# A change to a kernel

A Trainium2 kernel in raw Bass. Each change is traced through the code before it is run; then its result is given, and at the end why.

## The inputs

From the reference program:

~~~python
kernel_name = 'mk_xattn_ffn_d1_seqx_r4_9fed02'
~~~

The reference program's inputs, by name, type and shape:

~~~text
x: float32 [2, 1024, 256]
ctx_1024: float32 [2, 77, 256]
L0_xattn_Wq: float32 [256, 512]
L0_xattn_Wk: float32 [256, 512]
L0_xattn_Wv: float32 [256, 512]
L0_xattn_Wo: float32 [512, 256]
L0_xattn_bo: float32 [256]
L0_ffn_Wg: float32 [16, 256]
L0_ffn_We_gate: float32 [16, 128, 256]
L0_ffn_We_up: float32 [16, 128, 256]
L0_ffn_We_down: float32 [16, 256, 128]
L0_ffn_Ws_gate: float32 [512, 256]
L0_ffn_Ws_up: float32 [512, 256]
L0_ffn_Ws_down: float32 [256, 512]
L0_ffn_Wsg: float32 [1, 256]
~~~

## The kernel

This version passes the check below. Parts that the changes do not touch are left out, as marked.

~~~python
from contextlib import ExitStack
import concourse.bass as bass
from concourse import mybir
ALU = mybir.AluOpType
ACT = mybir.ActivationFunctionType
AX = mybir.AxisListType.X
F32 = mybir.dt.float32
BF16 = mybir.dt.bfloat16
I32 = mybir.dt.int32
# ... lines 10 to 16 stand in the diff
MASKED = -3.0e38
def build(nc, x, ctx_t, wk, wv, wq_t, wo, bo, w_router, w_expert, w_shared_in, w_shared_out, out):
    B, N, D = x.shape
    KD = D // P
    INNER = wk.shape[1]
    PAIRS = INNER // P
    M = ctx_t.shape[1] // B
    H = 2 * PAIRS
    HM = H * M
    HALF = HM // 2
    HH = H // 2
    KEYS = [min(P, HM - c) for c in range(0, HM, P)]
    KC = len(KEYS)
    SCALE = float(INNER // H) ** -0.5
    TB = N // P
    T = B * TB
    E = w_expert.shape[0]
    EW = w_expert.shape[2]
    NR = w_router.shape[1]
    SJ = w_shared_out.shape[0] // P
    SHID = SJ * P
    G4 = 4
# ... lines 39 to 46 stand in the diff
        def psum(name, shape):
            return ctx.enter_context(nc.psum_tensor(name, shape, F32))
# ... lines 49 to 60 stand in the diff
        we_sb = sb("we_sb", [P, E, EW])
# ... lines 62 to 68 stand in the diff
        rstd1 = sb("rstd1", [P, T])
        newton1 = sb("newton1", [P, T])
# ... lines 71 to 78 left out
        xn2 = sb("xn2", [P, 2, D])
# ... lines 80 to 94 left out
        picked = sb("picked", [P, T, E], BF16)
        picked_t = sb("picked_t", [P, E], BF16)
# ... lines 97 to 102 stand in the diff
        counts = sb("counts", [P, E])
        ntiles = sb("ntiles", [P, E])
        base = sb("base", [P, E])
        base_end = sb("base_end", [P, E])
        base_row = sb("base_row", [P, E])
        past = sb("past", [1, ET, E])
        ewf = sb("ewf", [1, ET])
        expert_off = sb("expert_off", [1, ET], I32)
        posf = sb("posf", [P, 2, T])
        pos = sb("pos", [P, 2, T], U32)
# ... lines 113 to 117 left out
        quad = psum("quad", [P, 2, 2, BANK])
        turned = psum("turned", [P, 2, BANK])
        result = psum("result", [P, 2, BANK])
        turned_flat = turned[:, :, :].rearrange("p a n -> p (a n)")
        result_x = result[:, 0, 0:D]
        vt_sb = scratch[:, :].rearrange("p (j b c) -> p j b c", j=PAIRS, b=B)
        second = scratch[:, 0:T * D].rearrange("p (t d) -> p t d", t=T)
        g_sb = folded[:, 0:B * KD * HM].rearrange("p (b k n) -> p b k n", b=B, k=KD)
        vo_sb = folded[:, B * KD * HM:].rearrange("p (b c n) -> p b c n", b=B, c=KC)
        at = [0]
        def part(n, size):
# ... lines 129 to 161 stand in the diff
            return (turned if j < 2 else result)[:, j % 2, 0:B * M]
        def vo_ps(n):
# ... lines 164 to 181 stand in the diff
            sp.dma_start(ctx_sb[:, :, :], ctx_t.rearrange("(k p) m -> p k m", p=P)).then_inc(S["kv_w_in"], 16)
            sp.dma_start(wk_sb[:, :, :], wk.rearrange("(k p) n -> p k n", p=P)).then_inc(S["kv_w_in"], 16)
            sp.dma_start(wqt_sb[:, :, :], wq_t.rearrange("(j p) n -> p j n", p=P)).then_inc(S["wq_in"], 16)
            sp.dma_start(wv_sb[:, :, :], wv.rearrange("(k p) n -> p k n", p=P)).then_inc(S["wv_in"], 16)
            sp.dma_start(wo_sb[:, :, :], wo.rearrange("(j p) n -> p j n", p=P)).then_inc(S["wo_in"], 16)
# ... lines 187 to 221 stand in the diff
                b, tb = t // TB, t % TB
                sp.dma_start(out_rows[:, b, tb - 1:tb + 1, :], x_all[:, t - 1:t + 1, :]).then_inc(S["out_stored"], 16)
            sp.wait_ge(S["out_stored"], 16 * (T // 2))
        @block.gpsimd
        def _(pool):
            link = [0]
            def linked(ins):
                link[0] += 1
                ins.then_inc(S["pool_link"], 1)
# ... lines 231 to 244 stand in the diff
                for s in range(NEWTON):
                    pool.tensor_tensor(w, y, y, ALU.mult)
                    if s == 0:
                        pool.tensor_scalar(hv, v, -0.5, None, ALU.mult)
                    pool.drain()
                    pool.tensor_scalar(w, w, hv, 1.5, ALU.mult, ALU.add)
                    pool.drain()
                    last = pool.tensor_tensor(y, y, w, ALU.mult)
                    if s < NEWTON - 1:
                        pool.drain()
                last.then_inc(S["rstd2_set"], 1)
            def normalize(t, par):
                pool.wait_ge(S["recip_set"], t + 1)
# ... lines 258 to 274 stand in the diff
            for t in range(LOOP1, T + 1):
                step(t, t % 2, True)
            linked(pool.iota(rank_first[:, :], pattern=[[-1, E]], base=E, channel_multiplier=0,
                             allow_small_or_imprecise_dtypes=True))
            pool.iota(step_rows[:, :], pattern=[[P, T]], base=0, channel_multiplier=0,
                      allow_small_or_imprecise_dtypes=True).then_inc(S["consts_set"], 1)
            pool.iota(tile_no[:, :], pattern=[[1, ET]], base=0, channel_multiplier=0,
                      allow_small_or_imprecise_dtypes=True).then_inc(S["consts_set"], 1)
            linked(pool.memset(before[:, :, :], 1.0))
            linked(pool.memset(earlier[:, :], 1.0))
            pool.memset(ones[:, :], 1.0).then_inc(S["consts_set"], 1)
            pool.affine_select(out=before[:, :, :], in_=before[:, :, :], compare_op=ALU.is_gt, fill=0.0, base=0,
                               pattern=[[1, E], [-1, E]], channel_multiplier=0).then_inc(S["consts_set"], 1)
            pool.affine_select(out=earlier[:, :], in_=earlier[:, :], compare_op=ALU.is_gt, fill=0.0, base=0,
# ... lines 289 to 307 stand in the diff
            def kv_t(w, ps_of, ready):
                for j in range(PAIRS):
                    for k in range(KD):
                        last = mm(ps_of(j), w[:, k, j * P:(j + 1) * P], ctx_sb[:, k, :],
                                  start=(k == 0), stop=(k == KD - 1))
                    last.then_inc(ready, 1)
            def fold_q(n):
# ... lines 315 to 320 left out
                for j in range(PAIRS):
                    c = (j % 2) * 2 * M
                    last = mm(g_ps(n)[:, j // 2, c:c + 2 * M], wqt_sb[:, j, k * P:(k + 1) * P],
                              kt_sb[:, j, b, :, :].rearrange("p a m -> p (a m)"), start=True, stop=True)
                last.then_inc(S["g_in_ps"], 1)
            def fold_o(b):
                for c in range(KC):
                    n = b * KC + c
                    if n >= 2:
# ... lines 330 to 337 stand in the diff
                if not static or t >= 3:
                    pe.wait_ge(S["pt_set_dve"], t - 2)
                if static and 1 <= t < 3:
                    pe.wait_ge(S["xt_set"], t)
                for k in range(KD):
                    last = transpose(turned[:, 1, (k + 1) * P:(k + 2) * P], xn1[:, par, k * P:(k + 1) * P], ident[:, :])
                last.then_inc(S["xt_in_ps"], 1)
            def scores(t, par, static=False):
                pe.wait_ge(S["xt_set"], t + 1)
                if not static or t >= 2:
                    pe.wait_ge(S["shifted"], t - 1)
                for half in range(2):
                    for k in range(KD):
                        last = mm(quad[:, par, half, 0:HALF], xt[:, par, k, :],
                                  g_sb[:, t // TB, k, half * HALF:(half + 1) * HALF],
                                  start=(k == 0), stop=(k == KD - 1))
                last.then_inc(S["scores_in_ps"], 1)
            def turn_probs(t, par, static=False):
# ... lines 356 to 360 left out
                for c in range(KC):
                    last = transpose(turned_flat[0:KEYS[c], c * P:(c + 1) * P], probs[:, par, c * P:c * P + KEYS[c]], ident[:, :])
                last.then_inc(S["pt_in_ps"], 1)
            def attend(t, par, static=False):
# ... lines 365 to 368 left out
                for c in range(KC):
                    last = mm(result_x, pt_sb[0:KEYS[c], c, :], vo_sb[0:KEYS[c], t // TB, c, :],
                              start=(c == 0), stop=(c == KC - 1))
                last.then_inc(S["attn_in_ps"], 1)
            def turn_xn2(t, par, static=False):
                pe.wait_ge(S["xn2_set"], t + 1)
                if not static or t >= 1:
                    pe.wait_ge(S["xn2t_set"], t)
                for k in range(KD):
                    last = transpose(result[:, 1, k * P:(k + 1) * P], xn2[:, par, k * P:(k + 1) * P], ident[:, :])
                last.then_inc(S["xn2t_in_ps"], 1)
            pe.wait_ge(S["kv_w_in"], 32)
            kv_t(wk_sb, lambda j: quad[:, j // 2, j % 2, 0:B * M], S["kt_in_ps"])
            pe.wait_ge(S["wv_in"], 16)
            kv_t(wv_sb, vt_ps, S["vt_in_ps"])
            pe.wait_ge(S["wq_in"], 16)
# ... lines 385 to 390 left out
            turn_x(1, 1, True)
            pe.wait_ge(S["g_set_dve"], KD)
# ... lines 393 to 398 stand in the diff
            fold_q(3)
            pe.wait_ge(S["g_set_dve"], B * KD)
# ... lines 401 to 405 left out
            def step(t, par, static=False):
                turn_probs(t, par, static)
                if not static or t + 2 < T:
                    scores(t + 2, par, static)
# ... lines 410 to 422 stand in the diff
                pe.wait_ge(S["xn2t_set"], G4 * (g + 1))
                if g == 0:
                    pe.wait_ge(S["shifted"], T)
                if g >= 2:
                    pe.wait_ge(S["lt_set"], g - 1)
                for k in range(KD):
                    last = mm(quad[0:NR, 0, g % 2, :], wr_sb[:, k, :], x2t_all[:, k, g * GT:(g + 1) * GT],
                              start=(k == 0), stop=(k == KD - 1))
                last.then_inc(S["lt_in_ps"], 1)
            for g in range(T // G4):
                pe.wait_ge(S["lt_set"], g + 1)
                for t in range(G4 * g, G4 * (g + 1)):
                    last = transpose(turned[:, 0, t * SCORE_W:t * SCORE_W + NR], lt_sb[:, t * P:(t + 1) * P], ident[0:NR, 0:NR])
            last.then_inc(S["logits_in_ps"], 1)
            def shared_in(g):
                for j in range(SJ):
                    n = g * SJ + j
                    if n >= 2:
                        pe.wait_ge(S["hs_set"], n - 1)
                    for half, ready in ((0, S["gate_in_ps"]), (1, S["up_in_ps"])):
                        for k in range(KD):
                            c = half * SHID + j * P
                            last = mm(quad[:, j % 2, half, :], wsi_sb[:, k, c:c + P], x2t_all[:, k, g * GT:(g + 1) * GT],
                                      start=(k == 0), stop=(k == KD - 1))
                        last.then_inc(ready, 1)
            def shared_out(g):
                pe.wait_ge(S["hs_set"], (g + 1) * SJ)
                for t in range(G4):
                    n = g * G4 + t
                    if n >= 2:
                        pe.wait_ge(S["shared_added"], n - 1)
                    for j in range(SJ):
                        last = mm(result[:, t % 2, 0:D], hs[:, g % 2, j, t * P:(t + 1) * P], wso_sb[:, j, :],
                                  start=(j == 0), stop=(j == SJ - 1))
                    last.then_inc(S["down_in_ps"], 1)
            pe.wait_ge(S["ws_in"], 32)
# ... lines 459 to 462 left out
            mm(ranks, earlier[:, :], picked[:, :, :].rearrange("p t e -> p (t e)"), start=True, stop=False)
            for t in range(T - 1):
                later = T - 1 - t
                last = mm(turned[:, 1, (t + 1) * E:T * E].rearrange("p (t e) -> p t e", e=E), ones[:, :],
                          picked[:, t, :].unsqueeze(1).to_broadcast([P, later, E]), start=False, stop=(t == T - 2))
            last.then_inc(S["ranks_in_ps"], 1)
            pe.wait_ge(S["picked_t_set"], 1)
# ... lines 470 to 526 stand in the diff
            copy = nc.scalar.copy
            x_rows = rows(x)
# ... lines 529 to 535 stand in the diff
                for a in range(2):
                    q = slice(a * P // 2, (a + 1) * P // 2)
                    at = (2 * j + a) * M
                    copy(vt_sb[q, j, :, at:at + M],
                         vt_ps(j)[q, :].rearrange("p (b m) -> p b m", b=B)).then_inc(S["vt_set"], 1)
            def g_out(n):
                act.wait_ge(S["g_in_ps"], n + 1)
                copy(g_sb[:, n // KD, n % KD, HALF:HM], g_ps(n)[:, 1, 0:HALF]).then_inc(S["g_set_act"], 1)
            def xt_out(t, par, static=False):
                act.wait_ge(S["xt_in_ps"], t + 1)
                if not static or t >= 2:
                    act.wait_ge(S["scores_in_ps"], t - 1)
                copy(xt[:, par, :, :].rearrange("p k c -> p (k c)"), turned[:, 1, P:P + D]).then_inc(S["xt_set"], 1)
            def vo_out(n):
                act.wait_ge(S["vo_in_ps"], n + 1)
                b, c = n // KC, n % KC
                copy(vo_sb[0:KEYS[c], b, c, :], vo_ps(n)[0:KEYS[c], :]).then_inc(S["vo_set"], 1)
# ... lines 553 to 567 left out
            def pt_out(t):
                act.wait_ge(S["pt_in_ps"], t + 1)
                copy(pt_sb[:, 0:KC - 1, :].rearrange("p c k -> p (c k)"), turned[:, 0, :]).then_inc(S["pt_set_act"], 1)
            def xn2t_out(t):
                act.wait_ge(S["xn2t_in_ps"], t + 1)
                copy(x2t_all[:, :, bass.ds(t * P, P)],
                     result[:, 1, 0:KD * P].rearrange("p (k c) -> p k c", k=KD)).then_inc(S["xn2t_set"], 1)
            def step(t, par, static=False):
                pt_out(t)
                if not static or t + 1 < T:
# ... lines 578 to 590 stand in the diff
                copy(lt_sb[:, g * GT:(g + 1) * GT], quad[0:NR, 0, g % 2, :]).then_inc(S["lt_set"], 1)
            def shared_tanh(n):
# ... lines 593 to 595 left out
                nc.scalar.activation(th[:, n % 2, :], quad[:, n % 2, 0, :], ACT.Tanh, scale=0.5).then_inc(S["tanh_set"], 1)
            shared_tanh(0)
# ... lines 598 to 604 stand in the diff
                if not static or t >= 2:
                    act.wait_ge(S["gu_in_ps"], t - 1)
                copy(xst[:, par, :, :].rearrange("p k c -> p (k c)"), turned[:, par, 0:D]).then_inc(S["xst_set"], 1)
            def expert_tanh(t, par, static=False):
                act.wait_ge(S["gu_in_ps"], t + 1)
                if not static or t >= 2:
# ... lines 611 to 640 stand in the diff
            v = nc.vector
            link = [0]
            def linked(ins):
                link[0] += 1
                ins.then_inc(S["dve_link"], 1)
                dve.wait_ge(S["dve_link"], link[0])
            dve.wait_ge(S["blocks_cleared"], 1)
            for j in range(PAIRS):
                dve.wait_ge(S["kt_in_ps"], j + 1)
                for a in range(2):
                    q = slice(a * P // 2, (a + 1) * P // 2)
                    v.tensor_copy(kt_sb[q, j, :, a, :],
                                  quad[q, j // 2, j % 2, 0:B * M].rearrange("p (b m) -> p b m", b=B)).then_inc(S["kt_set"], 1)
# ... lines 654 to 683 left out
                v.tensor_reduce(mx, s4, AX, ALU.max).then_inc(S["max_found"], 1)
# ... lines 685 to 689 left out
            def sums(t, par, static=False):
                dve.wait_ge(S["exps_set"], t + 1)
                v.tensor_reduce(ssum[:, par, :], probs[:, par, :].rearrange("p (h m) -> p h m", h=H), AX,
                                ALU.add).then_inc(S["summed"], 1)
                dve.wait_ge(S["summed"], t + 1)
                v.reciprocal(srec[:, par, :], ssum[:, par, :]).then_inc(S["recip_set"], 1)
# ... lines 696 to 705 left out
            norm1(G4, T)
            def pt_out(t):
                dve.wait_ge(S["pt_in_ps"], t + 1)
# ... lines 709 to 715 stand in the diff
                v.bn_stats(stats2[:, :], x_all[:, t, :]).then_inc(S["stats2_set"], 1)
                apart(dve)
                dve.wait_ge(S["stats2_set"], t + 1)
                v.bn_aggr(moments2[:, par, :], stats2[:, :]).then_inc(S["moments2_set"], 1)
                va, y, w = (z[:, par:par + 1] for z in (var2, rstd2, newton2))
                dve.wait_ge(S["moments2_set"], t + 1)
                v.tensor_scalar(va, moments2[:, par, 1:2], LN_EPS, None, ALU.add).then_inc(S["var2_set"], 1)
                dve.wait_ge(S["var2_set"], 2 * t + 1)
                v.tensor_scalar(w.bitcast(I32), va.bitcast(I32), 1, None, ALU.logical_shift_right).then_inc(S["var2_set"], 1)
                dve.wait_ge(S["var2_set"], 2 * t + 2)
                v.tensor_scalar(y.bitcast(I32), w.bitcast(I32), -1.0, float(RSQRT_MAGIC), ALU.mult,
                                ALU.add).then_inc(S["guess2_set"], 1)
            def apply2(t, par, static=False):
                dve.wait_ge(S["rstd2_set"], t + 1)
                if not static or t >= 2:
                    dve.wait_ge(S["xn2t_in_ps"], t - 1)
                    dve.wait_ge(xn2_saved[par], 8 * (t - par))
                v.tensor_scalar(xn2[:, par, :], x_all[:, t, :], moments2[:, par, 0:1], rstd2[:, par:par + 1],
                                ALU.subtract, ALU.mult).then_inc(S["xn2_set"], 1)
            def step(t, par, static=False):
                if not static or t + 1 < T:
                    shift(t + 1, 1 - par, static)
                if not static or t < T:
# ... lines 739 to 754 stand in the diff
            first_rank = rank_first[:, :].unsqueeze(1).to_broadcast([P, T, E])
            dve.wait_ge(S["logits_in_ps"], 1)
            linked(v.tensor_copy(lg[:, :, :], turned[:, 0, 0:T * SCORE_W].rearrange("p (t n) -> p t n", n=SCORE_W)[:, :, 0:NR]))
            dve.wait_ge(S["consts_set"], 5)
            def choose(l, top, oh):
                linked(v.tensor_reduce(top, l, AX, ALU.max))
                linked(v.tensor_tensor(eq[:, :, :], l, te(top), ALU.is_equal))
# ... lines 762 to 768 left out
            v.tensor_tensor(picked[:, :, :], oh1[:, :, :], oh2[:, :, :], ALU.add).then_inc(S["picked_set"], 1)
# ... lines 770 to 772 left out
            def shared_h(n):
                g, j = n // SJ, n % SJ
                dve.wait_ge(S["tanh_set"], n + 1)
                v.scalar_tensor_tensor(ga[:, n % 2, :], th[:, n % 2, :], 1.0, quad[:, j % 2, 0, :], ALU.add,
                                       ALU.mult).then_inc(S["ga_set"], 1)
                dve.wait_ge(S["ga_set"], n + 1)
                dve.wait_ge(S["up_in_ps"], n + 1)
                if g >= 2:
                    dve.wait_ge(S["down_in_ps"], (g - 1) * G4)
                v.tensor_tensor(hs[:, g % 2, j, :], ga[:, n % 2, :], quad[:, j % 2, 1, :], ALU.mult).then_inc(S["hs_set"], 1)
# ... lines 783 to 797 left out
            v.tensor_copy(pos[:, :, :], posf[:, :, :]).then_inc(S["pos_set"], 1)
            linked(v.tensor_tensor(base_end[:, :], base[:, :], ntiles[:, :], ALU.add))
            linked(v.tensor_tensor(past[:, :, :], base_end[0:1, :].unsqueeze(1).to_broadcast([1, ET, E]),
                                   tile_no[:, :].unsqueeze(2).to_broadcast([1, ET, E]), ALU.is_le))
            linked(v.tensor_reduce(ewf[:, :], past[:, :, :], AX, ALU.add))
            linked(v.tensor_scalar(ewf[:, :], ewf[:, :], float(E - 1), float(EW), ALU.min, ALU.mult))
            v.tensor_copy(expert_off[:, :], ewf[:, :]).then_inc(S["experts_set"], 1)
            dve.wait_ge(S["egap_set"], 1)
            linked(v.tensor_scalar(gap[:, :], egap[:, :], 2.0, 2.0, ALU.mult, ALU.add))
            linked(v.reciprocal(w12[:, 0, :], gap[:, :]))
# ... lines 808 to 820 stand in the diff
                v.scalar_tensor_tensor(ega[:, par, :], eth[:, par, :], 1.0, quad[:, 0, par, 0:P], ALU.add,
                                       ALU.mult).then_inc(S["ega_set"], 1)
# ... lines 823 to 825 left out
                v.tensor_tensor(eh[:, par, :], ega[:, par, :], quad[:, 0, par, P:2 * P], ALU.mult).then_inc(S["eh_set"], 1)
            def eht_out(t, par, static=False):
                dve.wait_ge(S["eht_in_ps"], t + 1)
                if not static or t >= 2:
                    dve.wait_ge(S["y_in_ps"], t - 1)
# ... lines 831 to 862 stand in the diff
    import numpy as np
# ... lines 864 to 867 left out
    B, N, D = x.shape
    M = c.shape[1]
    gate, up, down = a["L0_ffn_We_gate"], a["L0_ffn_We_up"], a["L0_ffn_We_down"]
    E, HID, _ = gate.shape
    KD = D // P
# ... lines 873 to 897 left out
~~~

## The check

Each version is built for the chip and then run in the instruction-level simulator with its race detector on. The run must end, and the outputs must be finite and agree with the reference within bounds. A version can fail by a data race, a semaphore race, a deadlock, NaN or inf, wrong values, a read of memory that it has not written, or a refusal by the build. The simulator fills memory that was never written with NaN and refuses most reads of bytes that still belong to an earlier tile.

## Change 1, to the kernel above

~~~diff
--- before.py
+++ after.py
@@ -10,7 +10,8 @@
 U32 = mybir.dt.uint32
 P = 128
 BANK = 512
-RING = 4
+XS_RING = 8
+YS_RING = 4
 LN_EPS = 1e-5
 RSQRT_MAGIC = 0x5F3759DF
 NEWTON = 3
@@ -39,8 +40,9 @@
     GT = G4 * P
     ET = 2 * T + E - 1
     SCORE_W = NR + 1
-    xs_dram = nc.dram_tensor("tokens_by_expert", (ET * P, D), F32, kind="Internal").ap()
-    ys_dram = nc.dram_tensor("results_by_expert", (ET * P, D), F32, kind="Internal").ap()
+    XW = D + 4
+    xs_dram = nc.dram_tensor("tokens_by_expert", (ET * P, XW), F32, kind="Internal").ap()
+    results_dram = nc.dram_tensor("results", (2 * T * P + P, D), F32, kind="Internal").ap()
     with ExitStack() as ctx:
         def sb(name, shape, dt=F32):
             return ctx.enter_context(nc.sbuf_tensor(name, shape, dt))
@@ -49,12 +51,13 @@
         def sem(name):
             return ctx.enter_context(nc.semaphore(name))
         x_all = sb("x_all", [P, T, D])
-        xn2_all = sb("xn2_all", [P, T, D])
+        xn2_all = sb("xn2_all", [P, T, XW])
         x2t_all = sb("x2t_all", [P, KD, T * P])
         scratch = sb("scratch", [P, PAIRS * B * KC * P])
         ctx_sb = sb("ctx_sb", [P, KD, B * M])
         attn_w = sb("attn_w", [P, 4, KD * INNER])
-        bo_sb = sb("bo_sb", [P, D])
+        bo_sb = sb("bo_sb", [1, D])
+        head0 = sb("head0", [1, P])
         kt_sb = sb("kt_sb", [P, PAIRS, B, 2, M])
         folded = sb("folded", [P, B * KD * HM + B * KC * D])
         wr_sb = sb("wr_sb", [P, KD, NR])
@@ -62,7 +65,7 @@
         wsi_sb = sb("wsi_sb", [P, KD, 2 * SHID])
         wso_sb = sb("wso_sb", [P, SJ, D])
         ident = sb("ident", [P, P])
-        zeros = sb("zeros", [P, D])
+        filler = sb("filler", [P, XW])
         stats = sb("stats", [P, T, 6])
         moments1 = sb("moments1", [P, T, 2])
         var1 = sb("var1", [P, T])
@@ -97,6 +100,7 @@
         earlier = sb("earlier", [P, P], BF16)
         ones = sb("ones", [P, P], BF16)
         rank_first = sb("rank_first", [P, E])
+        result_row = sb("result_row", [P, T], I32)
         step_rows = sb("step_rows", [P, T])
         before = sb("before", [P, E, E])
         tile_no = sb("tile_no", [1, ET])
@@ -129,33 +133,33 @@
             view = folded[:, at[0]:at[0] + n * size].rearrange("p (n c) -> p n c", n=n)
             at[0] += n * size
             return view
-        xs, ys = part(RING, D), part(RING, D)
+        xs, ys = part(XS_RING, XW), part(YS_RING, D)
         xst = part(2, KD * P).rearrange("p n (k c) -> p n k c", k=KD)
         eth, ega, eh, eht = part(2, P), part(2, P), part(2, P), part(2, P)
-        first = xn2_all
+        first = xn2_all[:, :, 0:D]
         lt_sb = scratch[0:NR, 0:T * P]
         wk_sb = attn_w[:, 0, :].rearrange("p (k n) -> p k n", k=KD)
         wv_sb = attn_w[:, 1, :].rearrange("p (k n) -> p k n", k=KD)
         wqt_sb = attn_w[:, 2, :].rearrange("p (j n) -> p j n", j=PAIRS)
         wo_sb = attn_w[:, 3, :].rearrange("p (j n) -> p j n", j=PAIRS)
         hs = attn_w[:, :, :].rearrange("p a (b n) -> p (a b) n", n=GT).rearrange("p (g j) n -> p g j n", g=2)
-        names = """kv_w_in wv_in wq_in wo_in bo_in wr_in ws_in we_in zero_filled zeros_set blocks_cleared
+        names = """kv_w_in wv_in wq_in wo_in bo_in wr_in ws_in we_in rows_filled filler_set blocks_cleared
             ident_cleared ident_set kt_in_ps kt_set vt_in_ps vt_set g_in_ps g_set_dve g_set_act vo_in_ps vo_set
             dve_link pool_link consts_set
-            xn1_set x_biased xt_in_ps xt_set scores_in_ps max_found shifted exps_set summed recip_set probs_set
+            xn1_set xt_in_ps xt_set scores_in_ps max_found shifted exps_set summed recip_set probs_set
             pt_in_ps pt_set_act pt_set_dve attn_in_ps x2_set stats2_set moments2_set var2_set guess2_set
             rstd2_set xn2_set xn2t_in_ps xn2t_set
             lt_in_ps lt_set logits_in_ps picked_set picked_t_set ranks_in_ps counts_in_ps gaps_set egap_set tgate_set
-            pos_set experts_set weights_set scattered
+            pos_set experts_set weights_set scattered first_sent rows_set head0_set
             gate_in_ps up_in_ps tanh_set ga_set hs_set down_in_ps shared_added
             xst_in_ps xst_set gu_in_ps eth_set ega_set eh_set eht_in_ps eht_set y_in_ps ys_set
             first_added combined out_stored""".split()
         S = {n: sem(n) for n in names}
         x_in = [sem(f"x_in{c}") for c in range(T // G4)]
         xn2_saved = [sem(f"xn2_saved{c}") for c in range(2)]
-        xs_in = [sem(f"xs_in{c}") for c in range(RING)]
-        ys_stored = [sem(f"ys_stored{c}") for c in range(RING)]
-        gathered = [sem(f"gathered{t}") for t in range(T)]
+        xs_in = [sem(f"xs_in{c}") for c in range(XS_RING)]
+        ys_sent = [sem(f"ys_sent{c}") for c in range(YS_RING)]
+        results_in = [sem(f"results_in{q}") for q in range(T // G4)]
         def g_ps(n):
             return quad[:, n, :, :] if n < KD else result[:, :, :]
         def vt_ps(j):
@@ -164,18 +168,22 @@
             return (turned if n % 2 else result)[:, 0, 0:D]
         def rows(ap):
             return ap.rearrange("b (p t) d -> p b t d", p=P)
-        LOOP0, LOOP1 = 2, T - 4
+        LOOP0, LOOP1 = 4, T - 4
         def tile_loop(eng, body):
             with eng.Fori(0, (LOOP1 - LOOP0) // 2) as i:
                 for c in range(2):
                     body(i * 2 + (LOOP0 + c), c)
-        ELOOP = (ET - 3) // RING * RING
-        def expert_loop(eng, body):
-            with eng.Fori(0, ELOOP // RING) as i:
-                for c in range(RING):
-                    body(i * RING + c, c, i)
+        ELOOP = (ET - 3) // XS_RING * XS_RING
+        def expert_steps(eng, step):
+            for t in range(XS_RING):
+                step(t, t, 0, t // YS_RING, True)
+            with eng.Fori(1, ELOOP // XS_RING) as i:
+                for c in range(XS_RING):
+                    step(i * XS_RING + c, c, i, i * (XS_RING // YS_RING) + c // YS_RING, False)
+            for t in range(ELOOP, ET):
+                step(t, t % XS_RING, t // XS_RING, t // YS_RING, True)
         def apart(eng):
-            eng.wait_ge(S["zeros_set"], 1)
+            eng.wait_ge(S["filler_set"], 1)
         block = ctx.enter_context(nc.Block())
         @block.sync
         def _(sp):
@@ -187,35 +195,39 @@
             sp.dma_start(wr_sb[:, :, :], w_router.rearrange("(k p) n -> p k n", p=P)).then_inc(S["wr_in"], 16)
             sp.dma_start(wsi_sb[:, :, :], w_shared_in.rearrange("(k p) n -> p k n", p=P)).then_inc(S["ws_in"], 16)
             sp.dma_start(wso_sb[:, :, :], w_shared_out.rearrange("(j p) n -> p j n", p=P)).then_inc(S["ws_in"], 16)
-            sp.wait_ge(S["zeros_set"], 1)
+            sp.wait_ge(S["filler_set"], 2)
             sp.dma_start(xs_dram.rearrange("(r p) d -> p r d", p=P),
-                         zeros[:, :].unsqueeze(1).to_broadcast([P, ET, D])).then_inc(S["zero_filled"], 16)
+                         filler[:, :].unsqueeze(1).to_broadcast([P, ET, XW])).then_inc(S["rows_filled"], 16)
             sp.dma_start(we_sb[:, :, :], w_expert.rearrange("e p n -> p e n")).then_inc(S["we_in"], 16)
             def save(t, par):
                 sp.wait_ge(S["xn2_set"], t + 1)
-                sp.dma_start(xn2_all[:, t, :], xn2[:, par, :]).then_inc(xn2_saved[par], 16)
+                sp.dma_start(xn2_all[:, t, 0:D], xn2[:, par, :]).then_inc(xn2_saved[par], 16)
             for t in range(LOOP0):
                 save(t, t % 2)
             tile_loop(sp, save)
             for t in range(LOOP1, T):
                 save(t, t % 2)
             sp.wait_ge(S["scattered"], 16 * 2 * T)
-            for t in range(RING):
+            for t in range(XS_RING):
                 sp.dma_start(xs[:, t, :], xs_dram[t * P:(t + 1) * P, :]).then_inc(xs_in[t], 16)
-            def load(t, slot):
-                sp.wait_ge(S["xst_in_ps"], t + 1)
-                sp.dma_start(xs[:, slot, :], xs_dram[bass.ds((t + RING) * P, P), :]).then_inc(xs_in[slot], 16)
-            def store(t, slot):
-                sp.wait_ge(S["ys_set"], t + 1)
-                sp.dma_start(ys_dram[bass.ds(t * P, P), :], ys[:, slot, :]).then_inc(ys_stored[slot], 16)
-            with sp.Fori(0, ELOOP // RING - 1) as i:
-                for c in range(RING):
-                    load(i * RING + c, c)
-                    store(i * RING + c, c)
-            for t in range(ELOOP - RING, ET):
-                if t + RING < ET:
-                    load(t, t % RING)
-                store(t, t % RING)
+            def load(t, c, i, r, static):
+                if not static or t + XS_RING < ET:
+                    sp.wait_ge(ys_sent[c % YS_RING], (r + 1) * 16)
+                    sp.dma_start(xs[:, c, :], xs_dram[bass.ds((t + XS_RING) * P, P), :]).then_inc(xs_in[c], 16)
+            for t in range(XS_RING):
+                load(t, t, 0, t // YS_RING, True)
+            with sp.Fori(1, ELOOP // XS_RING - 1) as i:
+                for c in range(XS_RING):
+                    load(i * XS_RING + c, c, i, i * (XS_RING // YS_RING) + c // YS_RING, False)
+            for t in range(ELOOP - XS_RING, ET):
+                load(t, t % XS_RING, t // XS_RING, t // YS_RING, True)
+            for slot in range(YS_RING):
+                sp.wait_ge(ys_sent[slot], 16 * len(range(slot, ET, YS_RING)))
+            for q in range(T // G4):
+                for c, buf in enumerate((first, second)):
+                    sp.dma_start(buf[:, q * G4:(q + 1) * G4, :],
+                                 results_dram[c * T * P:(c + 1) * T * P, :].rearrange("(p t) d -> p t d", p=P)[
+                                     :, q * G4:(q + 1) * G4, :]).then_inc(results_in[q], 16)
             out_rows = rows(out)
             for t in range(1, T, 2):
                 sp.wait_ge(S["combined"], t + 1)
@@ -231,14 +243,17 @@
                 pool.wait_ge(S["pool_link"], link[0])
             pool.memset(kt_sb[:, :, :, :, :], 0.0).then_inc(S["blocks_cleared"], 1)
             pool.memset(ident[:, :], 0.0).then_inc(S["ident_cleared"], 1)
-            pool.memset(zeros[:, :], 0.0).then_inc(S["zeros_set"], 1)
+            pool.memset(filler[:, :], 0.0).then_inc(S["filler_set"], 1)
             pool.wait_ge(S["ident_cleared"], 1)
             pool.affine_select(out=ident[:, :], in_=ident[:, :], compare_op=ALU.not_equal, fill=1.0, base=0,
                                pattern=[[-1, P]], channel_multiplier=1).then_inc(S["ident_set"], 1)
             pool.memset(scratch[:, :], 0.0).then_inc(S["blocks_cleared"], 1)
-            def bias(t):
-                pool.wait_ge(S["xn1_set"], t + 1)
-                pool.tensor_tensor(x_all[:, t, :], x_all[:, t, :], bo_sb[:, :], ALU.add).then_inc(S["x_biased"], 1)
+            linked(pool.memset(head0[:, :], 0.0))
+            pool.memset(head0[:, 0:M], 1.0).then_inc(S["head0_set"], 1)
+            pool.wait_ge(S["filler_set"], 1)
+            pool.iota(filler[:, D:D + 1].bitcast(I32), pattern=[[0, 1]], base=2 * T * P,
+                      channel_multiplier=1).then_inc(S["filler_set"], 1)
+            pool.iota(result_row[:, :], pattern=[[1, T]], base=0, channel_multiplier=T).then_inc(S["rows_set"], 1)
             def newton(t, par):
                 v, hv, y, w = (z[:, par:par + 1] for z in (var2, half2, rstd2, newton2))
                 pool.wait_ge(S["guess2_set"], t + 1)
@@ -258,17 +273,12 @@
                 p3 = probs[:, par, :].rearrange("p (h m) -> p h m", h=H)
                 pool.tensor_tensor(p3, p3, srec[:, par, :].unsqueeze(2).to_broadcast([P, H, M]),
                                    ALU.mult).then_inc(S["probs_set"], 1)
-            pool.wait_ge(S["bo_in"], 16)
-            for t in range(3):
-                bias(t)
             normalize(0, 0)
             def step(t, par, static=False):
-                if not static or t + 3 < T:
-                    bias(t + 3)
-                if not static or t >= 1:
-                    newton(t - 1, 1 - par)
                 if not static or t + 1 < T:
                     normalize(t + 1, 1 - par)
+                if not static or 1 <= t <= T:
+                    newton(t - 1, 1 - par)
             for t in range(LOOP0):
                 step(t, t % 2, True)
             tile_loop(pool, step)
@@ -289,19 +299,24 @@
                                pattern=[[1, P]], channel_multiplier=-1).then_inc(S["consts_set"], 1)
             for c in range(2):
                 pool.wait_ge(xn2_saved[c], 16 * (T // 2))
-            pool.wait_ge(S["zero_filled"], 16)
+            pool.wait_ge(S["rows_filled"], 16)
             pool.wait_ge(S["pos_set"], 1)
-            for t in range(T):
-                for c in range(2):
+            for c in range(2):
+                if c == 1:
+                    pool.wait_ge(S["scattered"], 16 * T)
+                pool.tensor_scalar(xn2_all[:, :, D].bitcast(I32), result_row[:, :], float(c * T * P), None,
+                                   ALU.add).then_inc(S["rows_set"], 1)
+                pool.wait_ge(S["rows_set"], c + 2)
+                for t in range(T):
                     pool.indirect_dma_start(xs_dram, bass.IndirectOffsetOnAxis(pos[:, c, t:t + 1], 0),
                                             xn2_all[:, t, :], None).then_inc(S["scattered"], 16)
-            pool.wait_ge(S["scattered"], 16 * 2 * T)
-            for slot in range(RING):
-                pool.wait_ge(ys_stored[slot], 16 * len(range(slot, ET, RING)))
-            for t in range(T):
-                for c, rows_of in enumerate((first, second)):
-                    pool.indirect_dma_start(rows_of[:, t, :], None, ys_dram,
-                                            bass.IndirectOffsetOnAxis(pos[:, c, t:t + 1], 0)).then_inc(gathered[t], 16)
+            def send(t, c, i, r, static):
+                due = t + 1 if static else pool.snap(t + 1)
+                apart(pool)
+                pool.wait_ge(S["ys_set"], due)
+                pool.indirect_dma_start(results_dram, bass.IndirectOffsetOnAxis(xs[:, c, D:D + 1].bitcast(U32), 0),
+                                        ys[:, c % YS_RING, :], None).then_inc(ys_sent[c % YS_RING], 16)
+            expert_steps(pool, send)
         @block.tensor
         def _(pe):
             mm, transpose = nc.tensor.matmul, nc.tensor.transpose
@@ -330,8 +345,10 @@
                         pe.wait_ge(S["vo_set"], n - 1)
                     pairs = [j for j in range(PAIRS) if j * 2 * M < c * P + KEYS[c] and (j + 1) * 2 * M > c * P]
                     for j in pairs:
-                        last = mm(vo_ps(n)[0:KEYS[c], :], vt_sb[:, j, b, c * P:c * P + KEYS[c]],
-                                  wo_sb[:, j, :], start=(j == pairs[0]), stop=(j == pairs[-1]))
+                        last = mm(vo_ps(n)[0:KEYS[c], :], vt_sb[:, j, b, c * P:c * P + KEYS[c]], wo_sb[:, j, :],
+                                  start=(j == pairs[0]), stop=(j == pairs[-1] and c > 0))
+                    if c == 0:
+                        last = mm(vo_ps(n)[0:KEYS[c], :], head0[:, :], bo_sb[:, :], start=False, stop=True)
                     last.then_inc(S["vo_in_ps"], 1)
             def turn_x(t, par, static=False):
                 pe.wait_ge(S["xn1_set"], t + 1)
@@ -393,6 +410,8 @@
             pe.wait_ge(S["g_set_act"], KD)
             scores(0, 0, True)
             pe.wait_ge(S["wo_in"], 16)
+            pe.wait_ge(S["bo_in"], 16)
+            pe.wait_ge(S["head0_set"], 1)
             fold_o(0)
             fold_q(2)
             turn_x(2, 0, True)
@@ -410,13 +429,14 @@
                 if not static or t + 3 < T:
                     turn_x(t + 3, 1 - par, static)
                 attend(t, par, static)
-                if not static or t >= 1:
-                    turn_xn2(t - 1, 1 - par, static)
+                if not static or t >= 2:
+                    turn_xn2(t - 2, par, static)
             for t in range(LOOP0):
                 step(t, t % 2, True)
             tile_loop(pe, step)
             for t in range(LOOP1, T):
                 step(t, t % 2, True)
+            turn_xn2(T - 2, 0, True)
             turn_xn2(T - 1, 1, True)
             pe.wait_ge(S["wr_in"], 16)
             for g in range(T // G4):
@@ -470,57 +490,54 @@
             mm(result[:, 1, 0:E], ones[:, :], picked_t[:, :], start=True, stop=True).then_inc(S["counts_in_ps"], 1)
             shared_in(1)
             shared_out(0)
+            shared_in(2)
             shared_out(1)
+            shared_out(2)
+            experts = we_sb[:, :, :].rearrange("p e n -> p (e n)")
+            def weights_at(t):
+                return pe.value_load(expert_off[0:1, bass.ds(t, 1)], min_val=0, max_val=(E - 1) * EW)
             def turn_xs(t, slot, par, load_no):
-                pe.wait_ge(xs_in[slot], 16 * load_no)
+                pe.wait_ge(xs_in[slot], load_no * 16)
                 for k in range(KD):
                     last = transpose(turned[:, par, k * P:(k + 1) * P], xs[:, slot, k * P:(k + 1) * P], ident[:, :])
                 last.then_inc(S["xst_in_ps"], 1)
-            def expert_in(t, par):
-                off = pe.value_load(expert_off[0:1, bass.ds(t, 1)], min_val=0, max_val=(E - 1) * EW)
+            def expert_in(t, par, off):
                 pe.wait_ge(S["xst_set"], t + 1)
-                we = we_sb[:, :, :].rearrange("p e n -> p (e n)")
                 for k in range(KD):
-                    last = mm(quad[:, 0, par, 0:2 * P], xst[:, par, k, :], we[:, bass.ds(off + k * 2 * P, 2 * P)],
+                    last = mm(quad[:, 0, par, 0:2 * P], xst[:, par, k, :], experts[:, bass.ds(off + k * 2 * P, 2 * P)],
                               start=(k == 0), stop=(k == KD - 1))
                 last.then_inc(S["gu_in_ps"], 1)
             def turn_h(t, par):
                 pe.wait_ge(S["eh_set"], t + 1)
                 transpose(quad[:, 1, par, 0:P], eh[:, par, :], ident[:, :]).then_inc(S["eht_in_ps"], 1)
-            def expert_out(t, par, static=False):
-                off = pe.value_load(expert_off[0:1, bass.ds(t, 1)], min_val=0, max_val=(E - 1) * EW)
+            def expert_out(t, par, off, static=False):
+                pe.wait_ge(S["eht_set"], t + 1)
                 if not static or t >= 2:
                     pe.wait_ge(S["ys_set"], t - 1)
-                pe.wait_ge(S["eht_set"], t + 1)
-                we = we_sb[:, :, :].rearrange("p e n -> p (e n)")
-                mm(result[:, par, 0:D], eht[:, par, :], we[:, bass.ds(off + KD * 2 * P, D)],
+                mm(result[:, par, 0:D], eht[:, par, :], experts[:, bass.ds(off + KD * 2 * P, D)],
                    start=True, stop=True).then_inc(S["y_in_ps"], 1)
             pe.wait_ge(S["experts_set"], 1)
             pe.wait_ge(S["we_in"], 16)
+            off0, off1 = weights_at(0), weights_at(1)
             turn_xs(0, 0, 0, 1)
             turn_xs(1, 1, 1, 1)
-            expert_in(0, 0)
+            expert_in(0, 0, off0)
             turn_xs(2, 2, 0, 1)
-            expert_in(1, 1)
-            pe.wait_ge(S["shared_added"], 2 * G4)
-            def expert_step(t, c, i, static=False):
+            expert_in(1, 1, off1)
+            pe.wait_ge(S["shared_added"], 3 * G4)
+            def expert_step(t, c, i, r, static):
+                more = not static or t + 2 < ET
+                off_in = weights_at(t + 2) if more else None
+                off_out = weights_at(t)
                 turn_h(t, c % 2)
                 if not static or t + 3 < ET:
-                    turn_xs(t + 3, (c + 3) % RING, (c + 1) % 2, i + (c + 3) // RING + 1)
-                if not static or t + 2 < ET:
-                    expert_in(t + 2, c % 2)
-                expert_out(t, c % 2, static)
-            for t in range(RING):
-                expert_step(t, t, 0, True)
-            with pe.Fori(1, ELOOP // RING) as i:
-                for c in range(RING):
-                    expert_step(i * RING + c, c, i)
-            for t in range(ELOOP, ET):
-                expert_step(t, t % RING, t // RING, True)
+                    turn_xs(t + 3, (c + 3) % XS_RING, (c + 1) % 2, i + ((c + 3) // XS_RING + 1))
+                if more:
+                    expert_in(t + 2, c % 2, off_in)
+                expert_out(t, c % 2, off_out, static)
+            expert_steps(pe, expert_step)
             pe.wait_ge(S["ys_set"], ET)
-            shared_in(2)
             shared_in(3)
-            shared_out(2)
             shared_out(3)
         @block.scalar
         def _(act):
@@ -529,7 +546,7 @@
             for c in range(T // G4):
                 b, tb = c * G4 // TB, c * G4 % TB
                 act.dma_start(x_all[:, c * G4:(c + 1) * G4, :], x_rows[:, b, tb:tb + G4, :]).then_inc(x_in[c], 16)
-            act.dma_start(bo_sb[:, :], bo.unsqueeze(0).to_broadcast([P, D])).then_inc(S["bo_in"], 16)
+            act.dma_start(bo_sb[:, :], bo.unsqueeze(0)).then_inc(S["bo_in"], 16)
             act.wait_ge(S["blocks_cleared"], 2)
             for j in range(PAIRS):
                 act.wait_ge(S["vt_in_ps"], j + 1)
@@ -578,13 +595,14 @@
                     exps(t + 1, 1 - par)
                 if not static or t + 3 < T:
                     xt_out(t + 3, 1 - par, static)
-                if not static or t >= 1:
-                    xn2t_out(t - 1)
+                if not static or t >= 2:
+                    xn2t_out(t - 2)
             for t in range(LOOP0):
                 step(t, t % 2, True)
             tile_loop(act, step)
             for t in range(LOOP1, T):
                 step(t, t % 2, True)
+            xn2t_out(T - 2)
             xn2t_out(T - 1)
             for g in range(T // G4):
                 act.wait_ge(S["lt_in_ps"], g + 1)
@@ -598,7 +616,7 @@
             act.wait_ge(S["gaps_set"], 1)
             nc.scalar.activation(tgate[:, :], lg[:, :, E], ACT.Tanh, scale=0.5).then_inc(S["tgate_set"], 1)
             nc.scalar.activation(egap[:, :], gap[:, :], ACT.Exp).then_inc(S["egap_set"], 1)
-            for n in range(1, 2 * SJ):
+            for n in range(1, 3 * SJ):
                 shared_tanh(n)
             def xst_out(t, par, static=False):
                 act.wait_ge(S["xst_in_ps"], t + 1)
@@ -611,30 +629,24 @@
                     act.wait_ge(S["ega_set"], t - 1)
                 nc.scalar.activation(eth[:, par, :], quad[:, 0, par, 0:P], ACT.Tanh,
                                      scale=0.5).then_inc(S["eth_set"], 1)
-            def y_out(t, c, i, static=False):
+            def y_out(t, c, r, static):
                 act.wait_ge(S["y_in_ps"], t + 1)
-                if not static or t >= RING:
-                    act.wait_ge(ys_stored[c], 16 * i)
-                copy(ys[:, c, :], result[:, c % 2, 0:D]).then_inc(S["ys_set"], 1)
+                if not static or t >= YS_RING:
+                    act.wait_ge(ys_sent[c % YS_RING], r * 16)
+                copy(ys[:, c % YS_RING, :], result[:, c % 2, 0:D]).then_inc(S["ys_set"], 1)
             xst_out(0, 0, True)
             xst_out(1, 1, True)
             expert_tanh(0, 0, True)
             xst_out(2, 0, True)
             expert_tanh(1, 1, True)
-            def expert_step(t, c, i, static=False):
+            def expert_step(t, c, i, r, static):
                 if not static or t + 3 < ET:
                     xst_out(t + 3, (c + 1) % 2)
                 if not static or t + 2 < ET:
                     expert_tanh(t + 2, c % 2)
-                y_out(t, c, i, static)
-            for t in range(RING):
-                expert_step(t, t, 0, True)
-            with act.Fori(1, ELOOP // RING) as i:
-                for c in range(RING):
-                    expert_step(i * RING + c, c, i)
-            for t in range(ELOOP, ET):
-                expert_step(t, t % RING, t // RING, True)
-            for n in range(2 * SJ, 4 * SJ):
+                y_out(t, c, r, static)
+            expert_steps(act, expert_step)
+            for n in range(3 * SJ, 4 * SJ):
                 shared_tanh(n)
         @block.vector
         def _(dve):
@@ -709,7 +721,6 @@
                 v.tensor_copy(pt_sb[0:KEYS[-1], KC - 1, :], turned[0:KEYS[-1], 1, 0:P]).then_inc(S["pt_set_dve"], 1)
             def residual(t, par):
                 dve.wait_ge(S["attn_in_ps"], t + 1)
-                dve.wait_ge(S["x_biased"], t + 1)
                 v.tensor_tensor(x_all[:, t, :], result_x, x_all[:, t, :], ALU.add).then_inc(S["x2_set"], 1)
                 apart(dve)
                 dve.wait_ge(S["x2_set"], t + 1)
@@ -739,16 +750,16 @@
                     pt_out(t)
                 if not static or t + 3 < T:
                     apply1(t + 3, 1 - par, static)
-                if not static or t >= 1:
-                    residual(t - 1, 1 - par)
                 if not static or t + 1 < T:
                     sums(t + 1, 1 - par, static)
-                if not static or t >= 1:
-                    apply2(t - 1, 1 - par, static)
+                if not static or 1 <= t <= T:
+                    residual(t - 1, 1 - par)
+                if not static or t >= 2:
+                    apply2(t - 2, par, static)
             for t in range(LOOP0):
                 step(t, t % 2, True)
             tile_loop(dve, step)
-            for t in range(LOOP1, T + 1):
+            for t in range(LOOP1, T + 2):
                 step(t, t % 2, True)
             def te(z):
                 return z.unsqueeze(2).to_broadcast([P, T, E])
@@ -808,13 +819,17 @@
             linked(v.tensor_tensor(w12[:, 1, :], w12[:, 0, :], egap[:, :], ALU.mult))
             dve.wait_ge(S["tgate_set"], 1)
             linked(v.tensor_scalar(sgate[:, :], tgate[:, :], 0.25, 0.25, ALU.mult, ALU.add))
-            for n in range(2, 2 * SJ):
-                shared_h(n)
             def add_shared(t):
                 dve.wait_ge(S["down_in_ps"], t + 1)
                 v.scalar_tensor_tensor(x_all[:, t, :], result[:, t % 2, 0:D], sgate[:, t:t + 1],
                                        x_all[:, t, :], ALU.mult, ALU.add).then_inc(S["shared_added"], 1)
-            for t in range(2 * G4):
+            for n in range(2, 2 * SJ):
+                shared_h(n)
+            for t in range(G4):
+                add_shared(t)
+            for n in range(2 * SJ, 3 * SJ):
+                shared_h(n)
+            for t in range(G4, 3 * G4):
                 add_shared(t)
             def expert_h(t, par, static=False):
                 dve.wait_ge(S["eth_set"], t + 1)
@@ -831,32 +846,26 @@
                 v.tensor_copy(eht[:, par, :], quad[:, 1, par, 0:P]).then_inc(S["eht_set"], 1)
             expert_h(0, 0, True)
             expert_h(1, 1, True)
-            def expert_step(t, c, i, static=False):
+            def expert_step(t, c, i, r, static):
                 eht_out(t, c % 2, static)
                 if not static or t + 2 < ET:
                     expert_h(t + 2, c % 2)
-            for t in range(RING):
-                expert_step(t, t, 0, True)
-            with dve.Fori(1, ELOOP // RING) as i:
-                for c in range(RING):
-                    expert_step(i * RING + c, c, i)
-            for t in range(ELOOP, ET):
-                expert_step(t, t % RING, t // RING, True)
+            expert_steps(dve, expert_step)
             def combine(t):
-                dve.wait_ge(gathered[t], 32)
+                dve.wait_ge(results_in[t // G4], 32)
                 dve.wait_ge(S["shared_added"], t + 1)
                 v.scalar_tensor_tensor(x_all[:, t, :], first[:, t, :], w12[:, 0, t:t + 1], x_all[:, t, :],
                                        ALU.mult, ALU.add).then_inc(S["first_added"], 1)
                 dve.wait_ge(S["first_added"], t + 1)
                 v.scalar_tensor_tensor(x_all[:, t, :], second[:, t, :], w12[:, 1, t:t + 1], x_all[:, t, :],
                                        ALU.mult, ALU.add).then_inc(S["combined"], 1)
-            for n in range(2 * SJ, 3 * SJ):
-                shared_h(n)
             for n in range(3 * SJ, 4 * SJ):
                 shared_h(n)
-            for t in range(2 * G4):
+                if n > 3 * SJ:
+                    combine(n - 3 * SJ - 1)
+            for t in range(SJ - 1, 3 * G4):
                 combine(t)
-            for t in range(2 * G4, T):
+            for t in range(3 * G4, T):
                 add_shared(t)
                 combine(t)
 def kernel(**inputs):
~~~

### Trace

1. Hunks in order.
 - `RING` splits into `XS_RING = 8` and `YS_RING = 4`.
 - `xs_dram` rows widen to `XW = D + 4`. `results_dram` (2TP+P rows) replaces `ys_dram`.
 - `xn2_all` widens to XW. `bo_sb` shrinks to [1, D]. `head0`, `filler` and `result_row` are new.
 - `xs` and `ys` are re-cut from `folded`; `first` becomes a slice; semaphores are renamed.
 - `LOOP0` becomes 4, and `expert_steps` replaces the expert loops.
 - SP: filler DMA, loads gated by `ys_sent`, one plain read-back of results.
 - Pool: bias removed, iotas added, row numbers put in column D, `send` scatters results.
 - PE: bias by a K=1 matmul, `turn_xn2` one step later, shared group 2 moved before the experts, weight offsets loaded early.
 - ACT and DVE: matching moves; `residual` drops `x_biased`; `combine` is interleaved.

2. Sizes. `g_ps` uses `quad[:, n]` for n < KD with extent 2, and `turn_x` fills `turned[:, 1, P:P + D]`, so KD=2, D=256, XW=260 fit. `pt_out` fills 512 columns for KC-1 chunks, giving KC=5. Four PAIRS give H=8, and B=2 fits `fold_q(3)`. `folded` holds 4·HM + 2560 words with HM above 512, so at least 4640. The parts need 2080 + 1024 + 512 + 1024 = 4640. They fit.

3. Does the bias by matmul equal the old add? `head0[:, 0:M]` is 1 and the rest 0, so the rows of `vo` for head 0's keys gain `bo`. Head 0's normalized probabilities sum to 1, so each token gains `bo` once. For c=0 the pair chain has stop False and the K=1 matmul ends it; `start=False` accumulates over the 128 partitions the chain wrote. PE waits `bo_in` and `head0_set`, and the two `head0` memsets are separated by `linked`. The dropped `x_biased` leaves `x_all` with DVE as the writer before `residual`. The arithmetic closes.

4. Attention pipeline, middle trip t=6.
 - DVE: sums(7), residual(5), apply2(4). Pool: normalize(7), newton(5). PE: attend(6), turn_xn2(4). ACT: xn2t_out(4).
 - apply2(4) needs `rstd2_set` 5, from newton(4) in Pool step 5. newton(5) needs residual(5), which needs attend(5) of PE step 5. No cycle.
 - Could residual(6) overwrite `moments2[0]` or `rstd2[0]` early? apply2(4), which itself waits for newton(4), precedes it on DVE, and residual(6) writes neither before its wait for `x2_set` 7, which a DVE instruction after apply2(4) raises.
 - Ends: static t=2 starts apply2(0). DVE runs to T+1, so apply2(T-1) is issued. PE and ACT add T-2 and T-1 after the loop. Loop t starts at 4, so t-2 ≥ 2 satisfies every unguarded wait.

5. Shared groups, SJ=4. PE runs out(0), in(2), out(1), out(2). `hs` slot 0 for g=2 waits `down_in_ps` 4, given by out(0). out(0) token 3 needs `shared_added` 2, and DVE adds 0..3 before shared_h(8). in(2) at n=10 needs `hs_set` 9, given by shared_h(8). out(1) token 6 needs `shared_added` 5, and DVE adds 4..11 after shared_h(11). No cycle. PE waits `shared_added` 12 before expert outputs reuse `result`. Later, combine covers 0,1,2 inside n=13..15, then 3..11, then 12..15: every tile once.

6. Expert ring. T=16, and for E=16 ET=47, ELOOP=40. Static 0..7, loop 8..39, tail 40..46. turn_xs at t=31 reads load 34, slot 2, load_no = 3 + (7+3)//8 + 1 = 5, correct. load(t=8) waits `ys_sent[0]` 48, which is sends 0, 4 and 8. y_out(8) waits `ys_sent[0]` 32 before overwriting `ys` slot 0, so only one send per semaphore is in flight. SP's last load is t=38 for tile 46. These counts close.

7. Is `result_row` ordered before its read? Its iota is followed by the newton drains on Pool, and the PSUM page of the Trainium skill says a drain waits for the engine to go idle. `rows_set` waits of 2 and 3 cover the column write; the second write waits `scattered` 16·T, so the first scatters have finished reading. Values p·T+t+c·T·P stay below 2^24, exact in fp32. The read-back `"(p t) d -> p t d"` matches that numbering.

8. Who writes the widened `xn2_all`? The save is `xn2_all[:, t, 0:D]`. The row number is `xn2_all[:, :, D].bitcast(I32)`. The scatter sends `xn2_all[:, t, :]`, words 0..259. Words 257, 258 and 259 of each row have no printed writer. `filler` is memset over its full width, but it goes to `xs_dram`, not to `xn2_all`. The attention-phase memsets printed are of `kt_sb`, `ident`, `scratch`, `head0` and `filler`. So the first scatter (c=0, t=0) reads 3 words per partition that were never written, copying them to `xs_dram` and then into `xs`. Does any arithmetic consume them? `turn_xs` takes words 0..255 and `send` takes word 256, so no output value depends on them. Still, the DMA does read unwritten bytes, which the check names as a failure. Omitted lines are unchanged and cannot name XW; whether one clears the whole tensor cannot be seen.

9. Do sends overlap in DRAM? Padding in partition p always carries row 2TP+p. Within one send the rows are unique. Between sends t and t+1, both with padding at p, the same row is written, and send t+1 waits only `ys_set`, not send t's `ys_sent`. The DMA page of the Trainium skill says two DMAs on one queue are not ordered in their writes. So these trash rows are an unordered write-write pair. Their content is never read back, since SP reads only 2TP rows, but a detector resolving indirect addresses would report it.

10. Weighing. The pipeline, counts, banks and arithmetic close. Two faults remain: the scatter of three unwritten words per row, met first and on every schedule, and later the overlapping trash-row writes. Neither changes an output, so a pass remains possible if DMA copies of padding are not examined. The forecast is a refusal at the first scatter for reading memory never written.

Verdict before the run: it reads memory that it has not written, or goes out of bounds (chance of passing: 42 in 100).

### Result

The version read memory that it had not written, or went out of bounds.

~~~text
RuntimeError: Attempt to read data for sbuf tensor xn2_all (id: 7) accessed memory that's partially uninitialized
~~~

## Trying a fix

Step 8 found it: the message's `xn2_all` is the scatter source `xn2_all[:, t, :]`, XW = D + 4 words. Saves supply 0 to D-1 and `rows_set` writes supply D; D + 1 to D + 3 have no printed writer. They need a completed fill before the first scatter.

~~~diff
--- before.py
+++ after.py
@@ -251,4 +251,5 @@
             linked(pool.memset(head0[:, :], 0.0))
             pool.memset(head0[:, 0:M], 1.0).then_inc(S["head0_set"], 1)
+            linked(pool.memset(xn2_all[:, :, D + 1:XW], 0.0))
             pool.wait_ge(S["filler_set"], 1)
             pool.iota(filler[:, D:D + 1].bitcast(I32), pattern=[[0, 1]], base=2 * T * P,
~~~

The memset fills the three missing words for every tile, and `linked` makes Pool wait for it long before the scatters. It touches neither the saves' words nor column D, so it adds no overlap and no space. The risk is what the first fault hid: the padding rows of step 9, written by successive sends without an order between them, may be reported as a race. A pass is still somewhat more likely. Chance of passing: 66 in 100.

The patched version failed with a data race.

~~~text
RaceCondition: Single-core race (core 0)
WRITE(results) without proper synchronization with prior op WRITE(results) that updates ys_sent2 to 16, but this WRITE only waited on ys_sent2 >= 0. Both are SDMA packets (numbered per (queue, engine) ring, over the whole run, in the order their producers registered them): prior is packet #34 on SWDGE queue 0 (qPoolDynamic) engine 8; current is packet #36 on SWDGE queue 0 (qPoolDynamic) engine 8: same ring (engine 8), but no packet from #34 up to (not including) #36 carries DMB or WB, and a bit on the later packet itself orders nothing before it. Remedy: DMB or WB on the earlier packet (or one [cut]
[cut]
~~~

### A second try, on top of the first

The first fault is gone; the trash-row overlap foreseen in step 9 now shows. Both WRITEs are to `results`; the prior one raises `ys_sent2` to 16, so it is send 2. The current packet, #36 against #34, is likely send 4. Padding in partition p always carries row 2TP + p, because one `filler` fills every tile, so two sends with padding there write one row. `send` waits only for `ys_set`, which never implies the preceding scatter landed; `ys_sent` of `y_out` is four sends old. Queue order does not order writes. The end of the message is cut. Each send must wait for its predecessor: slot (c - 1) % YS_RING at 16·(r + 1), or 16·r when c % YS_RING is 0. That chain covers all earlier sends, wherever padding lies; longer `results_dram` alone would not separate rows.

~~~diff
--- before.py
+++ after.py
@@ -315,4 +315,6 @@
                 due = t + 1 if static else pool.snap(t + 1)
                 apart(pool)
+                if not static or t >= 1:
+                    pool.wait_ge(ys_sent[(c - 1) % YS_RING], (r + (1 if c % YS_RING else 0)) * 16)
                 pool.wait_ge(S["ys_set"], due)
                 pool.indirect_dma_start(results_dram, bass.IndirectOffsetOnAxis(xs[:, c, D:D + 1].bitcast(U32), 0),
~~~

Send 4 now waits `ys_sent[3]` at 16, and send 3 had waited for send 2, so the reported pair is ordered; send 8 waits for 32, the count after sends 3 and 7. A send's completion needs nothing later, so no cycle arises, and a slot's next increment follows this wait on Pool. The remaining risks are the extra loop expression and some unreported fault further on; a pass is likely. Chance of passing: 83 in 100.

The patched version passed the check.

The pass confirms that both reported faults are gone, in the simulator only, since the patched version was not run on a chip. The memset alone had already moved the run past the first message. The wait cures the padding-row race but adds more order than needed: a send of a full tile shares no row with another, yet it also waits. Scatters of successive tiles no longer overlap. That send 4 was the current packet is not proven. The printed part of the message names `results` but no row, so that the contested rows are the padding rows is read from the code.

## Why change 1 failed

The first fault rests on the stated check, which refuses a read of memory never written. Before the change the rows of `xn2_all` were D words wide and the saves covered them whole.

The second rule is on the DMA page of the Trainium skill: two DMAs on one engine and queue may finish their writes in either order, and nothing orders writes across engines. The completion semaphore at its full count does. Before the change `store` wrote tile t to its own rows of `ys_dram`, so no two tiles' result writes met. The scatter by row number gave the padding of different tiles common rows.

On a chip both faults would be harmless by the code. The three words are copied to `xs_dram` and `xs`, but `turn_xs` uses words 0 to D-1 and `send` uses word D. The contested rows lie at or above 2TP, and SP reads back only the rows below (not run on a chip).

The trace in hindsight. Steps 8 and 9 decided it. Step 8 named words 257, 258 and 259 and conceded that left-out lines could hide a writer; the first message settles that they did not cover the rows. Step 9 named the kind of write pair that the second message reports, which the first had hidden. It spoke of sends t and t+1, but the overlap holds for any two sends with padding in the same partition and no wait between them. In the patched version each send waits for the one before. Step 6's ET=47 and ELOOP=40 rest on E=16, which the printed shape of `L0_ffn_We_gate` gives. Step 3 names DVE as the writer of `x_all` before `residual`; the printed writer there is the load that `act.dma_start(x_all[...])` issues, and neither fault turns on it.

To carry over. When a buffer's rows are widened to carry extra fields and a DMA sends the whole row, compare the words sent with the words each writer covers, padding included. Bytes that nobody consumes still fail a check on unwritten reads. Padding that is scattered to a shared dump row is a write like any other, and two such DMAs need a completion wait or, on Pool, an explicit drain between them, or rows of their own.
